# A change to a kernel

A Trainium2 kernel in raw Bass. Each change is traced through the code before it is run; then its result is given, and at the end why.

## The kernel

This version passes the check below. Parts that the changes do not touch are left out, as marked.

~~~python
import concourse.bass as bass
from concourse import mybir
from contextlib import ExitStack
P = 128
N = 1024
NT = N // P
D = 256
DC = D // P
EPS = 1e-5
MASKED = -1e30
UN = 4
def build(nc, A, out, stop=99):
    F32, BF16, I32, U32 = mybir.dt.float32, mybir.dt.bfloat16, mybir.dt.int32, mybir.dt.uint32
    F32R = mybir.dt.float32r
    ALU, ACT, AX = mybir.AluOpType, mybir.ActivationFunctionType, mybir.AxisListType
# ... lines 16 to 20 left out
    xn_rows = nc.dram_tensor("xn_rows", [N, D], F32, kind="Internal").ap()
# ... lines 22 to 24 left out
    with top:
# ... lines 26 to 28 left out
        xn = keep("xn", [P, NT, D + 1])
        xnT = keep("xnT", [P, DC, N])
        neg = keep("neg", [P, NT, N])
        ident = keep("ident", [P, P])
        ones_b = keep("ones_b", [P, P], BF16)
        before_b = keep("before_b", [P, P], BF16)
        iota_128 = keep("iota_128", [P, NT])
        iota_un = keep("iota_un", [P, NT])
        before_e = keep("before_e", [P, 16, 16])
# ... lines 38 to 41 left out
        wts = keep("wts", [P, 2, NT])
        etab = keep("etab", [1, 32], I32)
        more = keep("more", [1, 1], I32)
        table = keep("table", [P, 32], U32)
        dest = keep("dest", [P, 32], U32)
        own = keep("own", [P, 32])
        iota_row = keep("iota_row", [P, P])
        iota_p = keep("iota_p", [P, 1])
        pair_row = keep("pair_row", [P, 2, NT])
# ... lines 51 to 56 left out
            def sb(self, name, shape, dt=F32):
                return self.ctx.enter_context(nc.sbuf_tensor(f"{self.name}_{name}", shape, dt))
            def ps(self, name, shape, dt=F32):
                return self.ctx.enter_context(nc.psum_tensor(f"{self.name}_{name}", shape, dt))
            def sem(self, name):
                sems.append(nc.alloc_semaphore(f"{self.name}_{name}"))
                return sems[-1]
            def block(self):
                return self.ctx.enter_context(nc.Block(no_gpsimd_drain=True))
            def __exit__(self, *a):
                return self.ctx.__exit__(*a)
        def linker(eng, sem):
            count = [0]
            def link(ins):
                count[0] += 1
                ins.then_inc(sem, 1)
                eng.wait_ge(sem, count[0])
            return link
        def bc(ap, shape):
            return ap.to_broadcast(shape)
        def norm_gpsimd(pool, var_ready, rstd_ready):
            pool.wait_ge(var_ready, 1)
            nc.gpsimd.tensor_scalar(mean_var[:, :, 1:2], mean_var[:, :, 1:2], EPS, None, ALU.add)\
                .then_inc(rstd_ready, 1)
            pool.wait_ge(rstd_ready, 1)
            nc.gpsimd.tensor_tensor(rstd[:, :, :], mean_var[:, :, 1:2], power[:, :, :], ALU.pow)\
                .then_inc(rstd_ready, 1)
# ... lines 84 to 102 left out
        def norm_scalar(act, tps, tp_ready, xnT_ready):
            for t in range(NT):
                act.wait_ge(tp_ready, t + 1)
                nc.scalar.activation(xnT[:, :, t * P:(t + 1) * P], tps[t % len(tps)][:, :, :], ACT.Copy)\
                    .then_inc(xnT_ready, 1)
# ... lines 108 to 110 left out
            loaded, made, made_v = ph.sem("loaded"), ph.sem("made"), ph.sem("made_v")
            block = ph.block()
            @block.sync
            def _(sp):
                sp.dma_start(x[:, :, :], A["x"].rearrange("(t p) d -> p t d", p=P)).then_inc(loaded, 16)
                sp.dma_start(neighT[:, :, :], A["neighT"].rearrange("(c p) n -> p c n", p=P))\
                    .then_inc(neigh_loaded, 16)
                sp.wait_ge(loaded, 16)
# ... lines 119 to 159 left out
            exped, weighed, finished = ph.sem("exped"), ph.sem("weighed"), ph.sem("finished")
# ... lines 161 to 238 left out
                def turn(u):
                    pe.wait_ge(shifted, u + 1)
                    for hf in range(2):
                        if u >= 2:
                            pe.wait_ge(exped, 2 * (u - 2) + hf + 1)
                        for c in range(hf * NT // 2, (hf + 1) * NT // 2):
                            ins = nc.tensor.transpose(tp[u % 2][:, c, :], lm[u % 2][:, c * P:(c + 1) * P],
                                                      ident[:, :])
                        ins.then_inc(turned, 1)
# ... lines 248 to 268 left out
        def graph0():
            HID, OUT, ED = 32, 128, 32
            with Phase("g0") as ph:
# ... lines 272 to 277 left out
                with Phase("p0") as pp:
# ... lines 279 to 297 left out
                    loaded = pp.sem("loaded")
                    var_ready, rstd_ready = pp.sem("var_ready"), pp.sem("rstd_ready")
                    xn_ready, tp_ready, xnT_ready = pp.sem("xn"), pp.sem("tp"), pp.sem("xnT")
                    vd, mm, copied, tanhed = pp.sem("vd"), pp.sem("mm"), pp.sem("copied"), pp.sem("tanhed")
# ... lines 302 to 311 left out
                    ALL = 16 * len(loads)
                    @blk.sync
                    def _(sp):
                        for dst, src in loads:
                            sp.dma_start(dst, src).then_inc(loaded, 16)
                        for t in range(NT):
                            sp.dma_start(adj[:, t, :], A["adj"][t * P:(t + 1) * P, :]).then_inc(adj_loaded[t], 16)
                        sp.wait_ge(loaded, ALL)
                        sp.wait_ge(neigh_loaded, 16)
# ... lines 321 to 362 left out
                    def _(pool):
                        norm_gpsimd(pool, var_ready, rstd_ready)
# ... lines 365 to 407 left out
                S = ph.ps("S", [P, 2, 512])
# ... lines 409 to 432 left out
        def graph1():
            H, DH, SLOPE = 4, 64, 0.2
            with Phase("g1") as ph:
# ... lines 436 to 439 left out
                with Phase("p1") as pp:
# ... lines 441 to 445 left out
                    tps = [pp.ps(f"tps{n}", [P, DC, P]) for n in range(2)]
                    ps = [pp.ps(f"ps{n}", [P, 512]) for n in range(4)]
                    loaded, zeroed = pp.sem("loaded"), pp.sem("zeroed")
                    var_ready, rstd_ready = pp.sem("var_ready"), pp.sem("rstd_ready")
                    xn_ready, tp_ready, xnT_ready = pp.sem("xn"), pp.sem("tp"), pp.sem("xnT")
                    vd, mm, copied, spread = pp.sem("vd"), pp.sem("mm"), pp.sem("copied"), pp.sem("spread")
                    blk = pp.block()
                    ALL = 16 * (1 + 2 * H)
                    @blk.sync
                    def _(sp):
                        sp.dma_start(w[:, :, :], A["L1_gnn_WT"].rearrange("(c p) n -> p c n", p=P)).then_inc(loaded, 16)
                        sp.wait_ge(zeroed, 1)
                        for h in range(H):
                            part = slice(h % 2 * DH, (h % 2 + 1) * DH)
                            sp.dma_start(a_src[part, h // 2, h:h + 1], A["L1_gnn_a_src"][h, :].unsqueeze(1))\
                                .then_inc(loaded, 16)
                            sp.dma_start(a_dst[part, h, :], A["L1_gnn_a_dst"][h, :].unsqueeze(1)).then_inc(loaded, 16)
                        sp.wait_ge(loaded, ALL)
# ... lines 464 to 498 left out
                    def _(pool):
                        norm_gpsimd(pool, var_ready, rstd_ready)
                    @blk.scalar
                    def _(act):
                        norm_scalar(act, tps, tp_ready, xnT_ready)
# ... lines 504 to 545 left out
        def graph2():
            KINDS = 3
            with Phase("g2") as ph:
# ... lines 549 to 555 left out
                tps = [ph.ps(f"tps{n}", [P, DC, P]) for n in range(2)]
                psh = [ph.ps(f"psh{n}", [P, KINDS + 1, D]) for n in range(2)]
                pso = [ph.ps(f"pso{n}", [P, D]) for n in range(2)]
                loaded, vd, mm, split = ph.sem("loaded"), ph.sem("vd"), ph.sem("mm"), ph.sem("split")
                adjT_loaded = [ph.sem(f"adjT_loaded{n}") for n in range(2)]
                masked, summed, added = ph.sem("masked"), ph.sem("summed"), ph.sem("added")
                var_ready, rstd_ready = ph.sem("var_ready"), ph.sem("rstd_ready")
                xn_ready, tp_ready, xnT_ready = ph.sem("xn"), ph.sem("tp"), ph.sem("xnT")
# ... lines 564 to 605 left out
                def _(pool):
                    norm_gpsimd(pool, var_ready, rstd_ready)
                @block.scalar
                def _(act):
                    norm_scalar(act, tps, tp_ready, xnT_ready)
                    for t in range(NT):
                        act.wait_ge(cut, t + 1)
                        nc.scalar.activation(high[:, t, :, :], first12[t % 2][:, :, :], ACT.Copy).then_inc(rounded, 1)
# ... lines 614 to 646 left out
        def graph3():
            SLOPE = 0.2
            with Phase("g3") as ph:
# ... lines 650 to 653 left out
                with Phase("p3") as pp:
# ... lines 655 to 658 left out
                    tps = [pp.ps(f"tps{n}", [P, DC, P]) for n in range(2)]
                    ps = [pp.ps(f"ps{n}", [P, 512]) for n in range(4)]
                    loaded = pp.sem("loaded")
                    var_ready, rstd_ready = pp.sem("var_ready"), pp.sem("rstd_ready")
                    xn_ready, tp_ready, xnT_ready = pp.sem("xn"), pp.sem("tp"), pp.sem("xnT")
                    vd, mm, copied, spread = pp.sem("vd"), pp.sem("mm"), pp.sem("copied"), pp.sem("spread")
                    blk = pp.block()
                    @blk.sync
                    def _(sp):
                        sp.dma_start(w[:, :, :], A["L3_gnn_W"].rearrange("(c p) n -> p c n", p=P)).then_inc(loaded, 16)
                        sp.dma_start(a[:, :, :, :].rearrange("p k c o -> p (k c o)"),
                                     A["L3_gnn_aT"]).then_inc(loaded, 16)
                        sp.wait_ge(loaded, 32)
# ... lines 672 to 698 left out
                    def _(pool):
                        norm_gpsimd(pool, var_ready, rstd_ready)
                    @blk.scalar
                    def _(act):
                        norm_scalar(act, tps, tp_ready, xnT_ready)
                    @blk.vector
                    def _(dve):
# ... lines 706 to 708 left out
                        nc.vector.tensor_copy(a2b[:, :, :], bc(a[:, 1, :, :], [P, DC, P])).then_inc(spread, 1)
# ... lines 710 to 738 left out
                tp = [ph.ps(f"tp{n}", [P, K4, P]) for n in range(2)]
                pz = [ph.ps(f"pz{n}", [P, D]) for n in range(2)]
                loaded, turned, hpT_ready, mm = ph.sem("loaded"), ph.sem("turned"), ph.sem("hpT_ready"), ph.sem("mm")
                low_ready, ex_ready, done, vd = ph.sem("low_ready"), ph.sem("ex_ready"), ph.sem("done"), ph.sem("vd")
                block = ph.block()
                @block.sync
                def _(sp):
                    sp.dma_start(wt[:, :, :], A["L3_gnn_wtrans"].rearrange("(k p) n -> p k n", p=P)).then_inc(loaded, 16)
                    sp.wait_ge(loaded, 16)
                @block.tensor
                def _(pe):
                    def turn(t):
                        if t >= 2:
                            pe.wait_ge(hpT_ready, t - 1)
                        for k in range(K4):
                            ins = nc.tensor.transpose(tp[t % 2][:, k, :], hp[:, t, k // DC, k % DC * P:(k % DC + 1) * P],
                                                      ident[:, :])
                        ins.then_inc(turned, 1)
                    turn(0)
                    pe.wait_ge(loaded, 16)
# ... lines 759 to 769 left out
                def _(act):
                    for t in range(NT + 1):
                        if t < NT:
# ... lines 773 to 775 left out
                            nc.scalar.activation(hpT[:, t % 2, :, :], tp[t % 2][:, :, :], ACT.Copy).then_inc(hpT_ready, 1)
# ... lines 777 to 781 left out
                def _(dve):
                    link = linker(dve, vd)
                    for t in range(NT):
                        dve.wait_ge(mm, t + 1)
                        nc.vector.tensor_scalar(low[:, t % 2, :], pz[t % 2][:, :], 0.0, None, ALU.min).then_inc(low_ready, 1)
                        dve.wait_ge(ex_ready, t + 1)
                        link(nc.vector.scalar_tensor_tensor(out=z[:, t % 2, :], in0=pz[t % 2][:, :], scalar=0.0,
# ... lines 789 to 975 stand in the diff
                  for t in range(NT)]
            y_loaded = [ph.sem(f"y_loaded{t}") for t in range(NT)]
            var_ready, rstd_ready = ph.sem("var_ready"), ph.sem("rstd_ready")
            loaded, vd, stored, ready = ph.sem("loaded"), ph.sem("vd"), ph.sem("stored"), ph.sem("ready")
            if post_norm:
                z = ph.sb("z", [P, NT, D])
                gamma, beta = ph.sb("gamma", [P, D]), ph.sb("beta", [P, D])
            def load(sp):
# ... lines 984 to 986 left out
                if post_norm:
                    for dst, name in ((gamma, "L0_ffn_gamma"), (beta, "L0_ffn_beta")):
                        sp.dma_start(dst[:, :], A[name].unsqueeze(0).to_broadcast([P, D])).then_inc(loaded, 16)
                    sp.wait_ge(loaded, 32)
                if final:
                    o_v = out.rearrange("(t p) d -> p t d", p=P)
                    for t in range(NT):
                        sp.wait_ge(ready, t + 1)
                        sp.dma_start(o_v[:, t, :], x[:, t, :]).then_inc(stored, 16)
                    sp.wait_ge(stored, 16 * NT)
# ... lines 997 to 999 left out
            def add(dve):
                link = linker(dve, vd)
                for t in range(NT):
# ... lines 1003 to 1009 left out
                    nc.vector.scalar_tensor_tensor(out=acc, in0=yg[t][:, 1, :], scalar=wts[:, 1, t:t + 1],
                                                   in1=acc, op0=ALU.mult, op1=ALU.add).then_inc(ready, 1)
                if post_norm:
# ... lines 1013 to 1018 left out
                    ins.then_inc(var_ready, 1)
                    dve.wait_ge(var_ready, 1)
                    dve.wait_ge(loaded, 32)
# ... lines 1022 to 1026 left out
                    dve.wait_ge(rstd_ready, 2)
                    for t in range(NT):
                        ins = nc.vector.scalar_tensor_tensor(
                            out=z[:, t, :], in0=z[:, t, :], scalar=rstd[:, t, :], in1=beta[:, :],
                            op0=ALU.mult, op1=ALU.add)
# ... lines 1032 to 1038 stand in the diff
            FC = F // P
# ... lines 1040 to 1046 stand in the diff
                xs = [ph.sb(f"xs{n}", [P, D]) for n in range(UN)]
                ys = [ph.sb(f"ys{n}", [P, D]) for n in range(UN)]
                idx = [ph.sb(f"idx{n}", [P, 1], U32) for n in range(UN)]
                to = [ph.sb(f"to{n}", [P, 1], U32) for n in range(UN)]
                xsT = [ph.sb(f"xsT{n}", [P, DC, P]) for n in range(2)]
                hT = [xnT[:, n, 0:F].rearrange("p (f q) -> p f q", q=P) for n in range(2)]
                h_hi, h_lo = ([ph.sb(f"{k}{n}", [P, FC, P], F32R) for n in range(2)] for k in ("h_hi", "h_lo"))
                w2_hi, w2_lo = ([ph.sb(f"{k}{n}", [P, FC * D], F32R) for n in range(2)] for k in ("w2_hi", "w2_lo"))
# ... lines 1055 to 1063 stand in the diff
                y_stored = [ph.sem(f"y_stored{n}") for n in range(UN)]
                idx_ready, to_ready = ph.sem("idx_ready"), ph.sem("to_ready")
# ... lines 1066 to 1068 left out
                combine_load, combine_rstds, combine_add = combine(ph, shared, post_norm, final, w1)
                block = ph.block()
# ... lines 1071 to 1076 stand in the diff
                            step(i, b)
                    with eng.Fori(2, T // UN) as i:
                        with eng.If(i < further + 2):
# ... lines 1080 to 1084 left out
                def early(i, b, n):
                    return isinstance(i, int) and UN * i + b < n
                @block.sync
                def _(sp):
                    def step(i, b):
# ... lines 1090 to 1098 left out
                        sp.dma_start(w2[b][:, :], w2_v[bass.ds(e, 1), :, :].rearrange("a p c -> (a p) c"), **other)\
                            .then_inc(w2_loaded[b], 16)
# ... lines 1101 to 1106 stand in the diff
                @block.gpsimd
                def _(pool):
                    def store(i, b, signal):
                        t = UN * i + b
                        pool.wait_ge(y_ready, t + 1)
                        nc.gpsimd.tensor_copy(to[b][:, :], dest[:, bass.ds(t, 1)]).then_inc(to_ready, 1)
# ... lines 1113 to 1117 left out
                    def load(i, b):
                        t = UN * i + b
                        if not early(i, b, UN):
                            pool.wait_ge(turned, t - UN + 1)
                            pool.wait_ge(xs_loaded[b], 16 * i)
                        if isinstance(i, int) and t < first:
                            pool.dma_start(xs[b][:, :], xn_rows[t * P:(t + 1) * P, :]).then_inc(xs_loaded[b], 16)
                            return
                        nc.gpsimd.tensor_copy(idx[b][:, :], table[:, bass.ds(t - first, 1)]).then_inc(idx_ready, 1)
                        pool.wait_ge(idx_ready, t - first + 1)
                        pool.nop(nofuse=True)
                        pool.indirect_dma_start(out=xs[b][:, :], out_offset=None, in_=xn_rows[:, :],
                                                in_offset=bass.IndirectOffsetOnAxis(ap=idx[b][:, :], axis=0))\
                            .then_inc(xs_loaded[b], 16)
                    def step(i, b):
# ... lines 1133 to 1138 stand in the diff
                        store(last, b, last_stored)
                    combine_rstds(pool)
                @block.tensor
                def _(pe):
                    def turn(i, b):
                        t = UN * i + b
                        pe.wait_ge(xs_loaded[b], 16 * (i + 1))
                        if not early(i, b, 2):
                            pe.wait_ge(xsT_ready, t - 1)
                        for c in range(DC):
                            ins = nc.tensor.transpose(pT[b % 2][:, c, :], xs[b][:, c * P:(c + 1) * P], ident[:, :])
                        ins.then_inc(turned, 1)
# ... lines 1151 to 1174 left out
                    def step(i, b):
                        turn(i, b)
                        if not early(i, b, 1):
# ... lines 1178 to 1183 stand in the diff
                    fall(last, UN - 1)
                @block.scalar
                def _(act):
                    def step(i, b):
# ... lines 1188 to 1198 left out
                        else:
                            if not early(i, b, 2):
                                act.wait_ge(h_split, t - 1)
                            for f in range(FC):
                                b1 = w1[b][:, DC * F + f:DC * F + f + 1]
                                ins = nc.scalar.activation(hT[b % 2][:, f, :], pH[b % 2][:, f, :],
                                                           ACT.Relu if kind == "relu" else ACT.Gelu, bias=b1)
# ... lines 1206 to 1211 stand in the diff
                    def copy(i, b):
                        t = UN * i + b
                        dve.wait_ge(turned, t + 1)
                        if not early(i, b, 2):
                            dve.wait_ge(h_summed, t - 1)
                        nc.vector.tensor_copy(xsT[b % 2][:, :, :], pT[b % 2][:, :, :]).then_inc(xsT_ready, 1)
                    def product(i, b):
# ... lines 1219 to 1222 left out
                        nc.vector.tensor_tensor(hT[b % 2], sg[b % 2][:, :, :], pH[b % 2][:, FC:2 * FC, :],
                                                ALU.mult).then_inc(h_ready, 1)
                    def split_w2(i, b):
                        dve.wait_ge(w2_rounded, UN * i + b + 1)
                        nc.vector.tensor_tensor(w2_lo[b % 2][:, :], w2[b][:, :], w2_hi[b % 2][:, :].bitcast(F32),
                                                ALU.subtract).then_inc(w2_split, 1)
                    def split_h(i, b):
                        dve.wait_ge(h_rounded, UN * i + b + 1)
                        nc.vector.tensor_tensor(h_lo[b % 2][:, :, :], hT[b % 2], h_hi[b % 2][:, :, :].bitcast(F32),
                                                ALU.subtract).then_inc(h_split, 1)
# ... lines 1233 to 1242 left out
                    def step(i, b):
                        copy(i, b)
                        if not early(i, b, 1):
                            split_w2(*before(i, b, 1))
                            if kind == "silu":
                                product(*before(i, b, 1))
# ... lines 1249 to 1254 stand in the diff
                        product(last, UN - 1)
                    split_h(last, UN - 1)
# ... lines 1257 to 1259 left out
        def early_out():
            with Phase("early") as ph:
                stored = ph.sem("stored")
                block = ph.block()
                @block.sync
                def _(sp):
# ... lines 1266 to 1273 stand in the diff
                  graph1,
                  lambda: ffn(1, 8, 512, "gelu", "L1_ffn_gate_w", "L1_ffn_gate_b", all_probs=True),
                  graph2,
                  lambda: ffn(2, 8, 1024, "gelu", "L2_ffn_Wr", None, shared=1),
# ... lines 1278 to 1316 left out
def kernel(**inputs):
# ... lines 1318 to 1322 left out
    A = {n: nc.dram_tensor(n + "_in", v.shape, mybir.dt.from_np(v.dtype), kind="ExternalInput").ap()
# ... lines 1324 to 1328 left out
~~~

## The check

Each version is built for the chip and then run in the instruction-level simulator with its race detector on. The run must end, and the outputs must be finite and agree with the reference within bounds. A version can fail by a data race, a semaphore race, a deadlock, NaN or inf, wrong values, a read of memory that it has not written, or a refusal by the build. The simulator fills memory that was never written with NaN and refuses most reads of bytes that still belong to an earlier tile.

## Change 1, to the kernel above

~~~diff
--- before.py
+++ after.py
@@ -789,187 +789,179 @@
                                                             in1=ex[:, t % 2, :], op0=ALU.max, op1=ALU.add))
                         nc.vector.scalar_tensor_tensor(out=x[:, t, :], in0=z[:, t % 2, :], scalar=-1.0, in1=x[:, t, :],
                                                        op0=ALU.add, op1=ALU.add).then_inc(done, 1)
-        def gate(L, E, gw_name, gb_name, all_probs, shared):
+        def gate(ph, L, E, gw_name, gb_name, all_probs, shared, tps, room):
             first = NT if shared else 0
             T = loop_tiles(E, first)
             R = T - first
-            with Phase(f"r{L}") as ph:
-                gw = ph.sb("gw", [P, DC, E])
-                gb = ph.sb("gb", [P, E])
-                lg = ph.sb("lg", [P, NT, E])
-                ez = ph.sb("ez", [P, NT, E])
-                v8 = ph.sb("v8", [P, NT, 8])
-                i8 = ph.sb("i8", [P, NT, 8], U32)
-                idx = ph.sb("idx", [P, NT, 2])
-                oh = ph.sb("oh", [P, 2, NT, E])
-                both = ph.sb("both", [P, NT, E], BF16)
-                cnt = ph.sb("cnt", [P, E, 1])
-                over = ph.sb("over", [P, E, NT])
-                tiles = ph.sb("tiles", [P, E])
-                prev = ph.sb("prev", [P, E, E])
-                base = ph.sb("base", [P, E])
-                upto = ph.sb("upto", [P, E])
-                rank = ph.sb("rank", [P, NT, E])
-                prod = ph.sb("prod", [P, 2, NT, E])
-                posf = ph.sb("posf", [P, 2, NT])
-                pos = ph.sb("pos", [P, 2, NT], U32)
-                row_f, none = ph.sb("row_f", [P, R]), ph.sb("none", [P, R])
-                row_i = ph.sb("row_i", [P, R], U32)
-                slot_i, tile_i = ph.sb("slot_i", [P, 2 * NT], U32), ph.sb("tile_i", [P, 2 * NT], U32)
-                slot_f, tile_f = ph.sb("slot_f", [P, 2 * NT, 1]), ph.sb("tile_f", [P, 2 * NT, 1])
-                on_slot = ph.sb("on_slot", [P, 2 * NT, P], BF16)
-                on_tile = ph.sb("on_tile", [P, 2 * NT, R])
-                token = ph.sb("token", [P, 2 * NT, 2, R], BF16)
-                tokens = ph.sb("tokens", [P, 2, R])
-                past = ph.sb("past", [1, R, E])
-                et = ph.sb("et", [1, R])
-                used = ph.sb("used", [1, NT])
-                usedf = ph.sb("usedf", [1, 1])
-                den = ph.sb("den", [P, 3, NT])
-                tps = [ph.ps(f"tps{n}", [P, DC, P]) for n in range(4)]
-                psl = ph.ps("psl", [P, NT, E])
-                psr = ph.ps("psr", [P, NT, E])
-                psc = ph.ps("psc", [P, E])
-                pst = ph.ps("pst", [P, 2, R])
-                loaded, vd, mm, exped = ph.sem("loaded"), ph.sem("vd"), ph.sem("mm"), ph.sem("exped")
-                onehot, placed, centred = ph.sem("onehot"), ph.sem("placed"), ph.sem("centred")
-                stored = ph.sem("stored")
-                var_ready, rstd_ready = ph.sem("var_ready"), ph.sem("rstd_ready")
-                xn_ready, tp_ready, xnT_ready = ph.sem("xn"), ph.sem("tp"), ph.sem("xnT")
-                block = ph.block()
-                ALL = 32 if gb_name else 16
-                @block.sync
-                def _(sp):
-                    sp.dma_start(gw[:, :, :], A[gw_name].rearrange("(c p) n -> p c n", p=P)).then_inc(loaded, 16)
-                    if gb_name:
-                        sp.dma_start(gb[:, :], A[gb_name].unsqueeze(0).to_broadcast([P, E])).then_inc(loaded, 16)
-                    sp.wait_ge(xn_ready, NT)
-                    sp.dma_start(xn_rows.rearrange("(t p) d -> p t d", p=P), xn[:, :, 0:D]).then_inc(stored, 16)
-                    sp.wait_ge(stored, 16)
-                @block.tensor
-                def _(pe):
-                    def turn(t):
-                        pe.wait_ge(xn_ready, t + 1)
-                        if t >= 4:
-                            pe.wait_ge(xnT_ready, t - 3)
-                        for c in range(DC):
-                            ins = nc.tensor.transpose(tps[t % 4][:, c, :], xn[:, t, c * P:(c + 1) * P], ident[:, :])
-                        ins.then_inc(tp_ready, 1)
-                    for t in range(3):
-                        turn(t)
-                    pe.wait_ge(loaded, ALL)
-                    for t in range(NT):
-                        if t + 3 < NT:
-                            turn(t + 3)
-                        pe.wait_ge(xnT_ready, t + 1)
-                        for c in range(DC):
-                            ins = nc.tensor.matmul(psl[:, t, :], xnT[:, c, t * P:(t + 1) * P], gw[:, c, :],
-                                                   start=(c == 0), stop=(c == DC - 1))
-                    ins.then_inc(mm, 1)
-                    pe.wait_ge(onehot, 1)
-                    for t in range(NT):
-                        for q in range(t + 1):
-                            nc.tensor.matmul(psr[:, t, :], (before_b if q == t else ones_b)[:, :], both[:, q, :],
-                                             start=(q == 0), stop=(q == t))
-                    for q in range(NT):
-                        ins = nc.tensor.matmul(psc[:, :], ones_b[:, :], both[:, q, :], start=(q == 0), stop=(q == NT - 1))
-                    ins.then_inc(mm, 1)
-                    pe.wait_ge(placed, 1)
-                    for q in range(2 * NT):
-                        ins = nc.tensor.matmul(pst[:, :, :], on_slot[:, q, :], token[:, q, :, :],
-                                               start=(q == 0), stop=(q == 2 * NT - 1))
-                    ins.then_inc(mm, 1)
-                @block.scalar
-                def _(act):
-                    norm_scalar(act, tps, tp_ready, xnT_ready)
-                    act.wait_ge(centred, 1)
-                    nc.scalar.activation(ez[:, :, :], ez[:, :, :], ACT.Exp)
-                    nc.scalar.activation(den[:, 0, :], den[:, 0, :], ACT.Exp).then_inc(exped, 1)
-                @block.gpsimd
-                def _(pool):
-                    norm_gpsimd(pool, var_ready, rstd_ready)
-                @block.vector
-                def _(dve):
-                    link = linker(dve, vd)
-                    norm_vector(dve, link, var_ready, rstd_ready, xn_ready)
-                    dve.wait_ge(mm, 1)
-                    dve.wait_ge(loaded, ALL)
-                    if gb_name:
-                        link(nc.vector.tensor_tensor(lg[:, :, :], psl[:, :, :], bc(gb[:, :].unsqueeze(1), [P, NT, E]),
-                                                     ALU.add))
-                    else:
-                        link(nc.vector.tensor_copy(lg[:, :, :], psl[:, :, :]))
-                    for t in range(NT):
-                        ins = nc.vector.max(out=v8[:, t, :], in_=lg[:, t, :])
-                    link(ins)
-                    for t in range(NT):
-                        ins = nc.vector.max_index(out=i8[:, t, :], in_max=v8[:, t, :], in_values=lg[:, t, :])
-                    link(ins)
-                    link(nc.vector.tensor_copy(idx[:, :, :], i8[:, :, 0:2]))
-                    for k in range(2):
-                        ins = nc.vector.tensor_tensor(oh[:, k, :, :], bc(iota_row[:, 0:E].unsqueeze(1), [P, NT, E]),
-                                                      bc(idx[:, :, k:k + 1], [P, NT, E]), ALU.is_equal)
-                    link(ins)
-                    nc.vector.tensor_tensor(both[:, :, :], oh[:, 0, :, :], oh[:, 1, :, :], ALU.add).then_inc(onehot, 1)
-                    nc.vector.tensor_tensor(ez[:, :, :], lg[:, :, :], bc(v8[:, :, 0:1], [P, NT, E]), ALU.subtract)
-                    nc.vector.tensor_tensor(den[:, 0, :], v8[:, :, 1], v8[:, :, 0], ALU.subtract).then_inc(centred, 1)
-                    dve.wait_ge(exped, 1)
-                    if all_probs:
-                        link(nc.vector.tensor_reduce(den[:, 1, :], ez[:, :, :], AX.X, ALU.add))
-                    else:
-                        link(nc.vector.tensor_scalar(den[:, 1, :], den[:, 0, :], 1.0, None, ALU.add))
-                    link(nc.vector.reciprocal(wts[:, 0, :], den[:, 1, :]))
-                    nc.vector.tensor_tensor(wts[:, 1, :], den[:, 0, :], wts[:, 0, :], ALU.mult)
-                    dve.wait_ge(mm, 2)
-                    link(nc.vector.tensor_copy(cnt[:, :, 0], psc[:, :]))
-                    link(nc.vector.tensor_tensor(over[:, :, :], bc(cnt[:, :, :], [P, E, NT]),
-                                                 bc(iota_128[:, :].unsqueeze(1), [P, E, NT]), ALU.is_gt))
-                    link(nc.vector.tensor_reduce(tiles[:, :], over[:, :, :], AX.X, ALU.add))
-                    link(nc.vector.tensor_tensor(prev[:, :, :], bc(tiles[:, :].unsqueeze(1), [P, E, E]),
-                                                 before_e[:, 0:E, 0:E], ALU.mult))
-                    link(nc.vector.tensor_reduce(base[:, :], prev[:, :, :], AX.X, ALU.add))
-                    nc.vector.tensor_tensor(upto[:, :], base[:, :], tiles[:, :], ALU.add)
-                    link(nc.vector.scalar_tensor_tensor(out=rank[:, :, :], in0=bc(base[:, :].unsqueeze(1), [P, NT, E]),
-                                                        scalar=float(P), in1=psr[:, :, :], op0=ALU.mult, op1=ALU.add))
-                    for k in range(2):
-                        ins = nc.vector.tensor_tensor(prod[:, k, :, :], oh[:, k, :, :], rank[:, :, :], ALU.mult)
-                    link(ins)
-                    link(nc.vector.tensor_reduce(posf[:, :, :], prod[:, :, :, :], AX.X, ALU.add))
-                    link(nc.vector.tensor_copy(pos[:, :, :], posf[:, :, :]))
-                    pairs = pos[:, :, :].rearrange("p k t -> p (k t)")
-                    nc.vector.tensor_scalar(slot_i[:, :], pairs, P - 1, None, ALU.bitwise_and)
-                    link(nc.vector.tensor_scalar(tile_i[:, :], pairs, P.bit_length() - 1, None, ALU.logical_shift_right))
-                    nc.vector.tensor_copy(slot_f[:, :, 0], slot_i[:, :])
-                    link(nc.vector.tensor_copy(tile_f[:, :, 0], tile_i[:, :]))
-                    link(nc.vector.tensor_tensor(on_tile[:, :, :], bc(iota_row[:, 0:R].unsqueeze(1), [P, 2 * NT, R]),
-                                                 bc(tile_f[:, :, :], [P, 2 * NT, R]), ALU.is_equal))
-                    nc.vector.tensor_tensor(token[:, :, 0, :], on_tile[:, :, :],
-                                            bc(pair_row[:, :, :].rearrange("p k t -> p (k t)").unsqueeze(2), [P, 2 * NT, R]),
-                                            ALU.mult)
-                    nc.vector.tensor_scalar(token[:, :, 1, :], on_tile[:, :, :], iota_p[:, :], None, ALU.mult)
-                    nc.vector.tensor_tensor(on_slot[:, :, :], bc(iota_row[:, :].unsqueeze(1), [P, 2 * NT, P]),
-                                            bc(slot_f[:, :, :], [P, 2 * NT, P]), ALU.is_equal).then_inc(placed, 1)
-                    link(nc.vector.tensor_tensor(past[:, :, :], bc(upto[0:1, :].unsqueeze(1), [1, R, E]),
-                                                 bc(iota_row[0:1, 0:R].unsqueeze(2), [1, R, E]), ALU.is_le))
-                    link(nc.vector.tensor_reduce(et[:, :], past[:, :, :], AX.X, ALU.add))
-                    if shared:
-                        nc.vector.memset(etab[0:1, 0:first], E)
-                        nc.vector.tensor_copy(dest[:, 0:first], own[:, 0:first])
-                    nc.vector.tensor_scalar(etab[0:1, first:T], et[:, :], float(E - 1), None, ALU.min)
-                    link(nc.vector.tensor_scalar(used[:, :], iota_un[0:1, :], float(first), upto[0:1, E - 1:E],
-                                                 ALU.subtract, ALU.is_lt))
-                    link(nc.vector.tensor_reduce(usedf[:, :], used[:, :], AX.X, ALU.add))
-                    nc.vector.tensor_scalar(more[:, :], usedf[:, :], -2.0, None, ALU.add)
-                    dve.wait_ge(mm, 3)
-                    link(nc.vector.tensor_copy(tokens[:, :, :], pst[:, :, :]))
-                    link(nc.vector.scalar_tensor_tensor(out=row_f[:, :], in0=tokens[:, 0, :], scalar=float(P),
-                                                        in1=tokens[:, 1, :], op0=ALU.mult, op1=ALU.add))
-                    nc.vector.tensor_scalar(none[:, :], row_f[:, :], 0.0, None, ALU.is_equal)
-                    link(nc.vector.tensor_scalar(row_f[:, :], row_f[:, :], -float(P), 0.0, ALU.add, ALU.max))
-                    nc.vector.tensor_copy(row_i[:, :], row_f[:, :])
-                    link(nc.vector.tensor_tensor(none[:, :], none[:, :], own[:, first:T], ALU.mult))
-                    nc.vector.tensor_scalar(table[:, 0:R], row_i[:, :], N - 1, None, ALU.bitwise_and)
-                    nc.vector.tensor_tensor(dest[:, first:T], none[:, :], row_f[:, :], ALU.add)
+            gw = ph.sb("gw", [P, DC, E])
+            gb = ph.sb("gb", [P, E])
+            lg = ph.sb("lg", [P, NT, E])
+            ez = ph.sb("ez", [P, NT, E])
+            v8 = ph.sb("v8", [P, NT, 8])
+            i8 = ph.sb("i8", [P, NT, 8], U32)
+            idx = ph.sb("idx", [P, NT, 2])
+            oh = ph.sb("oh", [P, 2, NT, E])
+            both = ph.sb("both", [P, NT, E], BF16)
+            cnt = ph.sb("cnt", [P, E, 1])
+            over = ph.sb("over", [P, E, NT])
+            tiles = ph.sb("tiles", [P, E])
+            prev = ph.sb("prev", [P, E, E])
+            base = ph.sb("base", [P, E])
+            upto = ph.sb("upto", [P, E])
+            rank = ph.sb("rank", [P, NT, E])
+            prod = ph.sb("prod", [P, 2, NT, E])
+            posf = ph.sb("posf", [P, 2, NT])
+            pos = ph.sb("pos", [P, 2, NT], U32)
+            row_f, none = ph.sb("row_f", [P, R]), ph.sb("none", [P, R])
+            row_i = ph.sb("row_i", [P, R], U32)
+            slot_i, tile_i = ph.sb("slot_i", [P, 2 * NT], U32), ph.sb("tile_i", [P, 2 * NT], U32)
+            slot_f, tile_f = ph.sb("slot_f", [P, 2 * NT, 1]), ph.sb("tile_f", [P, 2 * NT, 1])
+            on_slot = ph.sb("on_slot", [P, 2 * NT, P], BF16)
+            on_tile = ph.sb("on_tile", [P, 2 * NT, R])
+            token = ph.sb("token", [P, 2 * NT, 2, R], BF16)
+            tokens = ph.sb("tokens", [P, 2, R])
+            past = ph.sb("past", [1, R, E])
+            et = ph.sb("et", [1, R])
+            used = ph.sb("used", [1, NT])
+            usedf = ph.sb("usedf", [1, 1])
+            den = ph.sb("den", [P, 3, NT])
+            psl = room[0][:, 0:NT * E].rearrange("p (t e) -> p t e", e=E)
+            psr = room[0][:, NT * E:2 * NT * E].rearrange("p (t e) -> p t e", e=E)
+            psc = room[1][:, 0:E]
+            pst = room[1][:, E:E + 2 * R].rearrange("p (k r) -> p k r", r=R)
+            loaded, vd, mm, exped = ph.sem("loaded"), ph.sem("vd"), ph.sem("mm"), ph.sem("exped")
+            onehot, placed, centred = ph.sem("onehot"), ph.sem("placed"), ph.sem("centred")
+            stored, tiles_known, rows_known = ph.sem("stored"), ph.sem("tiles_known"), ph.sem("rows_known")
+            var_ready, rstd_ready = ph.sem("var_ready"), ph.sem("rstd_ready")
+            xn_ready, tp_ready, xnT_ready = ph.sem("xn"), ph.sem("tp"), ph.sem("xnT")
+            ALL = 32 if gb_name else 16
+            def load_part(sp):
+                sp.dma_start(gw[:, :, :], A[gw_name].rearrange("(c p) n -> p c n", p=P)).then_inc(loaded, 16)
+                if gb_name:
+                    sp.dma_start(gb[:, :], A[gb_name].unsqueeze(0).to_broadcast([P, E])).then_inc(loaded, 16)
+                sp.wait_ge(xn_ready, NT)
+                sp.dma_start(xn_rows.rearrange("(t p) d -> p t d", p=P), xn[:, :, 0:D]).then_inc(stored, 16)
+            def tensor_part(pe):
+                def turn(t):
+                    pe.wait_ge(xn_ready, t + 1)
+                    if t >= 4:
+                        pe.wait_ge(xnT_ready, t - 3)
+                    for c in range(DC):
+                        ins = nc.tensor.transpose(tps[t % 4][:, c, :], xn[:, t, c * P:(c + 1) * P], ident[:, :])
+                    ins.then_inc(tp_ready, 1)
+                for t in range(3):
+                    turn(t)
+                pe.wait_ge(loaded, ALL)
+                for t in range(NT):
+                    if t + 3 < NT:
+                        turn(t + 3)
+                    pe.wait_ge(xnT_ready, t + 1)
+                    for c in range(DC):
+                        ins = nc.tensor.matmul(psl[:, t, :], xnT[:, c, t * P:(t + 1) * P], gw[:, c, :],
+                                               start=(c == 0), stop=(c == DC - 1))
+                ins.then_inc(mm, 1)
+                pe.wait_ge(onehot, 1)
+                for t in range(NT):
+                    for q in range(t + 1):
+                        nc.tensor.matmul(psr[:, t, :], (before_b if q == t else ones_b)[:, :], both[:, q, :],
+                                         start=(q == 0), stop=(q == t))
+                for q in range(NT):
+                    ins = nc.tensor.matmul(psc[:, :], ones_b[:, :], both[:, q, :], start=(q == 0), stop=(q == NT - 1))
+                ins.then_inc(mm, 1)
+                pe.wait_ge(placed, 1)
+                for q in range(2 * NT):
+                    ins = nc.tensor.matmul(pst[:, :, :], on_slot[:, q, :], token[:, q, :, :],
+                                           start=(q == 0), stop=(q == 2 * NT - 1))
+                ins.then_inc(mm, 1)
+            def scalar_part(act):
+                norm_scalar(act, tps, tp_ready, xnT_ready)
+                act.wait_ge(centred, 1)
+                nc.scalar.activation(ez[:, :, :], ez[:, :, :], ACT.Exp)
+                nc.scalar.activation(den[:, 0, :], den[:, 0, :], ACT.Exp).then_inc(exped, 1)
+            def pool_part(pool):
+                norm_gpsimd(pool, var_ready, rstd_ready)
+            def vector_part(dve):
+                link = linker(dve, vd)
+                norm_vector(dve, link, var_ready, rstd_ready, xn_ready)
+                dve.wait_ge(mm, 1)
+                dve.wait_ge(loaded, ALL)
+                if gb_name:
+                    link(nc.vector.tensor_tensor(lg[:, :, :], psl[:, :, :], bc(gb[:, :].unsqueeze(1), [P, NT, E]),
+                                                 ALU.add))
+                else:
+                    link(nc.vector.tensor_copy(lg[:, :, :], psl[:, :, :]))
+                for t in range(NT):
+                    ins = nc.vector.max(out=v8[:, t, :], in_=lg[:, t, :])
+                link(ins)
+                for t in range(NT):
+                    ins = nc.vector.max_index(out=i8[:, t, :], in_max=v8[:, t, :], in_values=lg[:, t, :])
+                link(ins)
+                link(nc.vector.tensor_copy(idx[:, :, :], i8[:, :, 0:2]))
+                for k in range(2):
+                    ins = nc.vector.tensor_tensor(oh[:, k, :, :], bc(iota_row[:, 0:E].unsqueeze(1), [P, NT, E]),
+                                                  bc(idx[:, :, k:k + 1], [P, NT, E]), ALU.is_equal)
+                link(ins)
+                nc.vector.tensor_tensor(both[:, :, :], oh[:, 0, :, :], oh[:, 1, :, :], ALU.add).then_inc(onehot, 1)
+                nc.vector.tensor_tensor(ez[:, :, :], lg[:, :, :], bc(v8[:, :, 0:1], [P, NT, E]), ALU.subtract)
+                nc.vector.tensor_tensor(den[:, 0, :], v8[:, :, 1], v8[:, :, 0], ALU.subtract).then_inc(centred, 1)
+                dve.wait_ge(exped, 1)
+                if all_probs:
+                    link(nc.vector.tensor_reduce(den[:, 1, :], ez[:, :, :], AX.X, ALU.add))
+                else:
+                    link(nc.vector.tensor_scalar(den[:, 1, :], den[:, 0, :], 1.0, None, ALU.add))
+                link(nc.vector.reciprocal(wts[:, 0, :], den[:, 1, :]))
+                nc.vector.tensor_tensor(wts[:, 1, :], den[:, 0, :], wts[:, 0, :], ALU.mult)
+                dve.wait_ge(mm, 2)
+                link(nc.vector.tensor_copy(cnt[:, :, 0], psc[:, :]))
+                link(nc.vector.tensor_tensor(over[:, :, :], bc(cnt[:, :, :], [P, E, NT]),
+                                             bc(iota_128[:, :].unsqueeze(1), [P, E, NT]), ALU.is_gt))
+                link(nc.vector.tensor_reduce(tiles[:, :], over[:, :, :], AX.X, ALU.add))
+                link(nc.vector.tensor_tensor(prev[:, :, :], bc(tiles[:, :].unsqueeze(1), [P, E, E]),
+                                             before_e[:, 0:E, 0:E], ALU.mult))
+                link(nc.vector.tensor_reduce(base[:, :], prev[:, :, :], AX.X, ALU.add))
+                nc.vector.tensor_tensor(upto[:, :], base[:, :], tiles[:, :], ALU.add)
+                link(nc.vector.scalar_tensor_tensor(out=rank[:, :, :], in0=bc(base[:, :].unsqueeze(1), [P, NT, E]),
+                                                    scalar=float(P), in1=psr[:, :, :], op0=ALU.mult, op1=ALU.add))
+                for k in range(2):
+                    ins = nc.vector.tensor_tensor(prod[:, k, :, :], oh[:, k, :, :], rank[:, :, :], ALU.mult)
+                link(ins)
+                link(nc.vector.tensor_reduce(posf[:, :, :], prod[:, :, :, :], AX.X, ALU.add))
+                link(nc.vector.tensor_copy(pos[:, :, :], posf[:, :, :]))
+                pairs = pos[:, :, :].rearrange("p k t -> p (k t)")
+                nc.vector.tensor_scalar(slot_i[:, :], pairs, P - 1, None, ALU.bitwise_and)
+                link(nc.vector.tensor_scalar(tile_i[:, :], pairs, P.bit_length() - 1, None, ALU.logical_shift_right))
+                nc.vector.tensor_copy(slot_f[:, :, 0], slot_i[:, :])
+                link(nc.vector.tensor_copy(tile_f[:, :, 0], tile_i[:, :]))
+                link(nc.vector.tensor_tensor(on_tile[:, :, :], bc(iota_row[:, 0:R].unsqueeze(1), [P, 2 * NT, R]),
+                                             bc(tile_f[:, :, :], [P, 2 * NT, R]), ALU.is_equal))
+                nc.vector.tensor_tensor(token[:, :, 0, :], on_tile[:, :, :],
+                                        bc(pair_row[:, :, :].rearrange("p k t -> p (k t)").unsqueeze(2), [P, 2 * NT, R]),
+                                        ALU.mult)
+                nc.vector.tensor_scalar(token[:, :, 1, :], on_tile[:, :, :], iota_p[:, :], None, ALU.mult)
+                nc.vector.tensor_tensor(on_slot[:, :, :], bc(iota_row[:, :].unsqueeze(1), [P, 2 * NT, P]),
+                                        bc(slot_f[:, :, :], [P, 2 * NT, P]), ALU.is_equal).then_inc(placed, 1)
+                link(nc.vector.tensor_tensor(past[:, :, :], bc(upto[0:1, :].unsqueeze(1), [1, R, E]),
+                                             bc(iota_row[0:1, 0:R].unsqueeze(2), [1, R, E]), ALU.is_le))
+                link(nc.vector.tensor_reduce(et[:, :], past[:, :, :], AX.X, ALU.add))
+                if shared:
+                    nc.vector.memset(etab[0:1, 0:first], E)
+                    nc.vector.tensor_copy(dest[:, 0:first], own[:, 0:first])
+                nc.vector.tensor_scalar(etab[0:1, first:T], et[:, :], float(E - 1), None, ALU.min)
+                link(nc.vector.tensor_scalar(used[:, :], iota_un[0:1, :], float(first), upto[0:1, E - 1:E],
+                                             ALU.subtract, ALU.is_lt))
+                link(nc.vector.tensor_reduce(usedf[:, :], used[:, :], AX.X, ALU.add))
+                nc.vector.tensor_scalar(more[:, :], usedf[:, :], -2.0, None, ALU.add).then_inc(tiles_known, 1)
+                dve.wait_ge(mm, 3)
+                link(nc.vector.tensor_copy(tokens[:, :, :], pst[:, :, :]))
+                link(nc.vector.scalar_tensor_tensor(out=row_f[:, :], in0=tokens[:, 0, :], scalar=float(P),
+                                                    in1=tokens[:, 1, :], op0=ALU.mult, op1=ALU.add))
+                nc.vector.tensor_scalar(none[:, :], row_f[:, :], 0.0, None, ALU.is_equal)
+                link(nc.vector.tensor_scalar(row_f[:, :], row_f[:, :], -float(P), 0.0, ALU.add, ALU.max))
+                nc.vector.tensor_copy(row_i[:, :], row_f[:, :])
+                link(nc.vector.tensor_tensor(none[:, :], none[:, :], own[:, first:T], ALU.mult))
+                nc.vector.tensor_scalar(table[:, 0:R], row_i[:, :], N - 1, None, ALU.bitwise_and)
+                nc.vector.tensor_tensor(dest[:, first:T], none[:, :], row_f[:, :], ALU.add).then_inc(rows_known, 1)
+            return load_part, pool_part, tensor_part, scalar_part, vector_part, tiles_known, rows_known, stored
         def combine(ph, shared, post_norm, final, room):
             K = 3 if shared else 2
             yg = [room[t % UN][:, t // UN * K * D:(t // UN + 1) * K * D].rearrange("p (k d) -> p k d", d=D)
@@ -1032,7 +1024,7 @@
                     link(ins)
                     nc.vector.tensor_tensor(x[:, :, :], x[:, :, :], z[:, :, :], ALU.add)
             return load, rstds, add
-        def experts(L, E, F, kind, shared, w1_name, w2_name, b2_name, post_norm, final):
+        def experts(L, E, F, kind, gw_name, gb_name, all_probs, shared, w1_name, w2_name, b2_name, post_norm, final):
             first = NT if shared else 0
             T = loop_tiles(E, first)
             EN = E + shared
@@ -1040,7 +1032,14 @@
             up = 2 if kind == "silu" else 1
             W1C = up * DC * F + (0 if kind == "silu" else FC)
             LEAST = (first + 2 * N // P) // UN
-            with Phase(f"e{L}") as ph:
+            with Phase(f"r{L}") as pr, Phase(f"e{L}") as ph:
+                pT = [pr.ps(f"pT{n}", [P, DC, P]) for n in range(2)]
+                pY = [pr.ps(f"pY{n}", [P, D]) for n in range(2)]
+                pH = [pr.ps(f"pH{n}", [P, up * FC, P]) for n in range(2)]
+                tps = [*pT, *(y[:, :].rearrange("p (c q) -> p c q", q=P) for y in pY)]
+                room = [h[:, :, :].rearrange("p f q -> p (f q)") for h in pH]
+                gate_load, gate_rstds, gate_tensor, gate_scalar, gate_vector, tiles_known, rows_known, rows_stored = \
+                    gate(pr, L, E, gw_name, gb_name, all_probs, shared, tps, room)
                 w1 = [ph.sb(f"w1{n}", [P, W1C]) for n in range(UN)]
                 w2 = [ph.sb(f"w2{n}", [P, FC * D]) for n in range(UN)]
                 b2 = [ph.sb(f"b2{n}", [P, D]) for n in range(UN)] if b2_name else None
@@ -1055,9 +1054,6 @@
                 h_rounded, h_split = ph.sem("h_rounded"), ph.sem("h_split")
                 w2_rounded, w2_split = ph.sem("w2_rounded"), ph.sem("w2_split")
                 sg = [ph.sb(f"sg{n}", [P, FC, P]) for n in range(2)] if kind == "silu" else None
-                pT = [ph.ps(f"pT{n}", [P, DC, P]) for n in range(2)]
-                pH = [ph.ps(f"pH{n}", [P, up * FC, P]) for n in range(2)]
-                pY = [ph.ps(f"pY{n}", [P, D]) for n in range(2)]
                 xs_loaded = [ph.sem(f"xs_loaded{n}") for n in range(UN)]
                 w1_loaded = [ph.sem(f"w1_loaded{n}") for n in range(UN)]
                 w2_loaded = [ph.sem(f"w2_loaded{n}") for n in range(UN)]
@@ -1071,6 +1067,7 @@
                 w1_v, w2_v = A[w1_name], A[w2_name]
                 W2_INC = 32 if b2_name else 16
                 def loop(eng, step):
+                    eng.wait_ge(tiles_known, 1)
                     further = eng.value_load(more[0:1, 0:1], min_val=LEAST - 2, max_val=T // UN - 2)
                     for i in range(2):
                         for b in range(UN):
@@ -1101,6 +1098,9 @@
                         if b2_name:
                             sp.dma_start(b2[b][:, :], A[b2_name][bass.ds(e, 1), :].to_broadcast([P, D]), **other)\
                                 .then_inc(w2_loaded[b], 16)
+                        if early(i, b, 1):
+                            sp.wait_ge(xs_loaded[0], 16)
+                    gate_load(sp)
                     loop(sp, step)
                     sp.wait_ge(last_stored, 16 * UN)
                     combine_load(sp)
@@ -1133,6 +1133,9 @@
                         load(i, b)
                         if not early(i, b, UN + 1):
                             store(*before(i, b, UN + 1), y_stored[(b - 1) % UN])
+                    gate_rstds(pool)
+                    pool.wait_ge(rows_known, 1)
+                    pool.wait_ge(rows_stored, 16)
                     last = loop(pool, step)
                     store(last - 1, UN - 1, y_stored[UN - 1])
                     for b in range(UN):
@@ -1178,6 +1181,7 @@
                             rise(*before(i, b, 1))
                         if not early(i, b, 2):
                             fall(*before(i, b, 2))
+                    gate_tensor(pe)
                     last = loop(pe, step)
                     rise(last, UN - 1)
                     fall(last, UN - 2)
@@ -1206,6 +1210,7 @@
                             ins.then_inc(h_ready, 1)
                         act.wait_ge(h_ready, t + 1)
                         nc.scalar.activation(h_hi[b % 2][:, :, :], hT[b % 2], ACT.Copy).then_inc(h_rounded, 1)
+                    gate_scalar(act)
                     loop(act, step)
                 @block.vector
                 def _(dve):
@@ -1249,6 +1254,7 @@
                             split_h(*before(i, b, 1))
                         if not early(i, b, 2):
                             end(*before(i, b, 2))
+                    gate_vector(dve)
                     last = loop(dve, step)
                     split_w2(last, UN - 1)
                     if kind == "silu":
@@ -1266,8 +1272,7 @@
                     sp.dma_start(out.rearrange("(t p) d -> p t d", p=P), x[:, :, :]).then_inc(stored, 16)
                     sp.wait_ge(stored, 16)
         def ffn(L, E, F, kind, gw, gb, b2=True, all_probs=False, shared=0, post_norm=False, final=False):
-            gate(L, E, gw, gb, all_probs, shared)
-            experts(L, E, F, kind, shared, f"w1_{L}", f"w2_{L}", f"b2_{L}" if b2 else None,
+            experts(L, E, F, kind, gw, gb, all_probs, shared, f"w1_{L}", f"w2_{L}", f"b2_{L}" if b2 else None,
                     post_norm, final)
         halves = [graph0,
                   lambda: ffn(0, 16, 512, "relu", "L0_ffn_gate_w", "L0_ffn_gate_b", post_norm=True),
~~~

### Trace

1. The hunks in order.
- Hunk 1: `gate` loses its Phase and block and returns five per-engine parts. `tps` and `room` come from the caller. `psl`, `psr` are views of `room[0]`; `psc`, `pst` are views of `room[1]`. New semaphores `tiles_known` and `rows_known`. `sp.wait_ge(stored, 16)` is removed.
- Hunk 2: signature of `experts`.
- Hunk 3: phases `r{L}` and `e{L}` are open together; `pT`, `pY`, `pH` are allocated in `pr`; `tps` = pT0, pT1, pY0, pY1; `room` = pH0, pH1.
- Hunk 4: old PSUM allocations removed.
- Hunk 5: `loop` starts with `wait_ge(tiles_known, 1)`.
- Hunk 6: the sync step 0 waits `xs_loaded[0] >= 16`; `gate_load(sp)` is added.
- Hunk 7: pool runs `gate_rstds`, waits `rows_known` 1 and `rows_stored` 16.
- Hunks 8 to 10: tensor, scalar and vector gate parts precede each loop.
- Hunk 11: `ffn` calls only `experts`.

2. PSUM space. A bank is 2 KiB per partition, 8 banks. pT is 256 fp32 = 1 KiB, pY 1 KiB, pH is `up*FC*128*4` bytes: with `up` = 1, F=512 gives 2 KiB, F=1024 gives 4 KiB. With a bank each for pT and pY, layer 2 takes 4 + 4 = 8 banks. These six tensors are the old experts set; the gate's eight tensors are gone, so nothing grows.

3. View extents. Layer 0, E=16: `psl` is columns 0:128, `psr` 128:256 of 512. `psc` is 0:16, `pst` 16:16+2R; `table` and `dest` have 32 columns, so R ≤ 32 and the end is at most 80. Every view lies in the first bank of its pH, and each matmul output is inside one bank. The rearranged `pst[:, :, :]` is a contiguous run of 2R fp32.

4. Do the shared banks break accumulation? The Trainium skill, PSUM — Partial Sum Buffer, states that a start matmul clears the written-bits of the whole bank but no data, and that matmuls complete in program order. `psl` groups t=0..7 close before `psr` begins. `psr[:, 0]` is one matmul, `psr[:, 3]` four, `psr[:, 7]` eight, each group consecutive and opened by `start=(q == 0)`. `psc` and `pst` are likewise sequential. No two groups are open in one bank together, and finished sums stay readable.

5. Bank conflicts in pH0 and pH1. The vector read of `psl` is under `link`, and `onehot` increments later; the `psr` matmuls follow `pe.wait_ge(onehot, 1)`. The vector read of `psr` follows `wait_ge(mm, 2)`, after which the tensor engine stands at `placed`. `psc` is copied under `link` before `placed`, and `pst` is written only after `pe.wait_ge(placed, 1)`. `pst` is read after `mm` reaches 3. All four pairs are ordered.

6. Reuse of pT and pY. Gate `turn(4)` waits `xnT_ready >= 1`, `turn(7)` waits 4. Before the last `psl` group, t=7, the tensor engine waits `xnT_ready >= 8`, so every scalar read of `tps` has completed before the experts' `turn` writes pT0 or `fall` writes pY. Whether pT0, pT1, pY0, pY1 get separate banks is decided by `psum_tensor` placement, which the printed lines do not give.

7. Reuse of pH. Can `rise` overwrite pH1 while the vector engine copies `pst`? The tensor engine's `turn(0, 0)` waits `xs_loaded[0] >= 16`. That load is issued by pool after `rows_known >= 1`, which the last vector gate instruction increments, after the linked copy of `pst`. So every expert matmul lies behind the whole vector gate part, for shared layers too, since the pool wait precedes `loop`.

8. `hT` aliases `xnT`. The gate's `psl` matmuls read `xnT` and signal `mm` = 1; the vector engine waits on it, then `rows_known`, the xs load, `turned`, and the expert chain precede any `hT` write. The scalar engine's own `xnT` writes are covered by `xnT_ready` = 8 in the same chain.

9. The removed block end and `stored` wait. `xn_rows` is read only by pool loads, now behind `pool.wait_ge(rows_stored, 16)`, with one DMA on that semaphore. `table` and `dest` are read by pool behind `rows_known`. The increment sits on the `dest` write; the `table` write is the instruction before it on the vector queue, which the PSUM page calls strict FIFO. `etab` is written by `memset` and `tensor_scalar` ahead of two linked instructions and the `tiles_known` increment. `more` is written by the instruction that carries `tiles_known`, and all five engines, vector included, wait on it before `value_load`. The sync engine's read of `etab` lies in left-out lines inside `step`, after that wait.

10. Unlinked vector writes read later on the vector engine. `wts[:, 1, :]` is written without a link, but many `link` waits follow before `combine_add` reads it. `wts` of the previous layer was read in an earlier block. `x`, `mean_var` and `rstd` are used by `norm_vector` first and by `combine` at the end; `norm_gpsimd` finishes at `rstd_ready` = 2 of the gate's own semaphore. Pool's `combine_rstds` follows its stores, which wait on `y_ready`, far behind the gate's normalisation.

11. Deadlock from the new waits? Sync: `gate_load` issues gw and gb, waits `xn_ready` 8 (vector, which needs only pool's `gate_rstds`, issued first), stores, waits `tiles_known`. Step (0,0): `early(0,0,1)` is 0 < 1, true; it issues expert 0's weights and waits `xs_loaded[0] >= 16`. Pool reaches `load(0,0)` after `rows_known`, `rows_stored` and `tiles_known`, none of which needs sync past that point. Steps (0,1) onward and the `Fori` trips skip the wait. No cycle forms.

12. Semaphore race on `xs_loaded[0]`? The next increment, to 32, comes at t=4 after `turned >= 1` and `xs_loaded[0] >= 16`. The value passes 16 only on the first DMA's full completion, so one DMA alone meets the new wait. `tiles_known` and `rows_known` each get a single increment. Gate and combine both name `loaded`, `vd`, `var_ready`, but under prefixes `r{L}_` and `e{L}_`, so they are separate objects.

13. SBUF and semaphore totals. Gate tiles now coexist with expert tiles. Largest gate tiles per partition at E=16, R ≤ 32: `on_slot` 4096 B, `on_tile` 2048, `token` 2048, `past` 2048, `oh`, `prod`, `prev` 1024 each; about 18 KiB in all. Printed keeps take about 50 KiB (`neg` 32768, `xn` 8224, `xnT` 8192). For layer 1 (F=512, gelu), w1 about 16 KiB, w2 16, split w2 16, h 8, small tiles about 14: well inside. For layer 2, `F=1024` as printed gives w1 32896 B, w2 32768, w2_hi/lo 32768, h_hi/lo 16384, xs/ys/b2 12288, xsT 2048: about 126 KiB, plus 50 and about 12 for the gate gives 188 KiB. `x`, `neighT` and layer 3's sizes are left out, so the total cannot be formed. Fourteen gate semaphores are allocated as before, plus two.

14. Weighing. No printed line yields a certain fault. The open risk is SBUF space in the wide layers, whose total is not printable; next is bank placement of pY used as transpose targets. The riskiest new access is `rise` writing pH over `psr` and `pst`, closed by `pool.wait_ge(rows_known, 1)` through `xs_loaded`. The forecast is a pass.

Verdict before the run: it passes the check (chance of passing: 72 in 100).

### Result

The version passed the check. It also gave the right result on a Trainium2 chip.

## Why change 1 passed

A near version failed with a data race:

~~~text
PsumBankConflict: PSUM bank conflict (core 0): Activation READ(r0_bank0) and the earlier PE WRITE(r0_bank0) both use PSUM bank 0, partitions 0-31, and nothing orders them: the earlier instruction is PE instruction #237 and engine Activation is only synchronized with PE instructions through #227.
Prior Instruction I-1802 :  PE Matmult out=[dt.float32@r0_bank0_set+304:[[512, 128], [1, 16]]] in=[dt.float32@r0_gw_set+16:[[32, 128], [1, 16]], dt.float32@xnT_set+1408:[[2048, 128], [1, 128]]] start_tensor_calc=False stop_tensor_calc=True tile_size=(128, 128) tile_position=(0, 0) 
[cut]
~~~

From that version to this one:

~~~diff
--- before.py
+++ after.py
@@ -1034,9 +1034,9 @@
             LEAST = (first + 2 * N // P) // UN
             with Phase(f"r{L}") as pr, Phase(f"e{L}") as ph:
-                banks = [pr.ps(f"bank{n}", [P, 2, D]) for n in range(4)]
-                pT = [bank[:, 0, :].rearrange("p (c q) -> p c q", q=P) for bank in banks[:2]]
-                pY = [bank[:, 0, :] for bank in banks[2:]]
-                tps = [bank[:, 0, :].rearrange("p (c q) -> p c q", q=P) for bank in banks]
-                room = [bank[:, 1, :] for bank in banks[:2]]
+                pT = [pr.ps(f"pT{n}", [P, DC, P]) for n in range(2)]
+                pY = [pr.ps(f"pY{n}", [P, D]) for n in range(2)]
+                pH = [pr.ps(f"pH{n}", [P, up * FC, P]) for n in range(2)]
+                tps = [*pT, *(y[:, :].rearrange("p (c q) -> p c q", q=P) for y in pY)]
+                room = [h[:, :, :].rearrange("p f q -> p (f q)") for h in pH]
                 gate_load, gate_rstds, gate_tensor, gate_scalar, gate_vector, tiles_known, rows_known, rows_stored = \
                     gate(pr, L, E, gw_name, gb_name, all_probs, shared, tps, room)
@@ -1055,5 +1055,4 @@
                 w2_rounded, w2_split = ph.sem("w2_rounded"), ph.sem("w2_split")
                 sg = [ph.sb(f"sg{n}", [P, FC, P]) for n in range(2)] if kind == "silu" else None
-                pH = [ph.ps(f"pH{n}", [P, up * FC, P]) for n in range(2)]
                 xs_loaded = [ph.sem(f"xs_loaded{n}") for n in range(UN)]
                 w1_loaded = [ph.sem(f"w1_loaded{n}") for n in range(UN)]
~~~

The merge is most fragile in PSUM, where gate results now live in expert tensors. The deciding rule is in the Trainium skill, PSUM — Partial Sum Buffer: two engines on one bank and quadrant at the same time collide, even on disjoint columns.

In the gate, `norm_scalar` reads `tps` while the tensor engine runs the `psl` matmuls. `pe.wait_ge(xnT_ready, t + 1)` orders those matmuls only behind copies up to t, and `tp_ready` orders a copy only behind its own transposes and the tensor instructions before them. The two streams overlap by design, so they need different banks. `room = [h[:, :, :].rearrange("p f q -> p (f q)") for h in pH]` provides that: `psl` sits in pH0, which no gate scalar instruction touches.

The near version had `tps` at `bank[:, 0, :]` and `room` at `bank[:, 1, :]` of one 2 KiB tensor. Its message names an Activation read of `r0_bank0` against I-1802, which reads `r0_gw_set` and `xnT_set` and writes offset 304 = 256 + 3·16, that is `psl[:, 3, :]`. The read is the copy for t=4 from `tps[0]`: the copy for t=0 is complete before that matmul, which waits `xnT_ready >= 4`. Ten tensor instructions follow the last transpose of `turn(4)` up to that matmul, which matches #227 to #237. By the skill page such a pair collides on a chip when the two accesses overlap in time; no chip run of the near version is shown.

The trace in hindsight. The forecast was right, but no step tested the pair that decided it: scalar reads of `tps` overlapping the `psl` matmuls. Steps 3, 5 and 7 covered pH only against vector reads and `rise`. Step 2's "nothing grows" holds against the experts' phase, and the recount 4 + 4 = 8 stands. Step 13 miscounts: the gate allocated thirteen semaphores before the change, not fourteen, and fifteen after it. Step 11 is loose in "expert 0's weights": in a shared layer `memset(etab[0:1, 0:first], E)` gives tile 0 the index E. Steps 2 and 6 rested on unprinted placement of pT and pY; steps 9 and 13 on left-out lines (the `etab` read, `x`, `neighT`, layer 3's sizes). The result settles SBUF space, semaphore count and bank placement: the build accepted the kernel and the race detector found no conflict.

To carry over. When one phase's PSUM results are placed inside another phase's tensors, list for each bank and quadrant every pair of engines that can be active together, including pipelined transpose copies against matmuls on other columns, and find a semaphore or a barrier that orders them, or a separate bank or quadrant, for each pair.
